# A change to a kernel

A Trainium2 kernel in Tile for eight cores. Each change is traced through the code before it is run; then its result is given, and at the end why.

## The inputs

From the reference program:

~~~python
kernel_name = 'mk_seq_postln_d1_jaxref_r4_a90ee1'
~~~

The reference program's inputs, by name, type and shape, before any split over the cores:

~~~text
L0_attn_x: bfloat16 [1, 4096, 512]
L0_attn_Wq: bfloat16 [2048, 512]
L0_attn_Wk: bfloat16 [512, 512]
L0_attn_Wv: bfloat16 [512, 512]
L0_attn_Wo: bfloat16 [512, 2048]
L0_ffn_SU_ug: bfloat16 [512]
L0_ffn_SU_dp: bfloat16 [2048]
L0_ffn_Wscale_ug: bfloat16 [4096]
L0_ffn_Wscale_dp: bfloat16 [512]
L0_ffn_W_up: bfloat16 [2048, 512]
L0_ffn_W_gate: bfloat16 [2048, 512]
L0_ffn_W_down: bfloat16 [512, 2048]
~~~

## The kernel

This version passes the check below.

~~~python
import numpy as np
import ml_dtypes
import concourse.bass as bass
import concourse.tile as tile
from concourse.libnrt import PhysicalAddress, get_dma_mask_from_physical, logical_to_physical_core_id
from concourse import mybir
BF = mybir.dt.bfloat16
F32 = mybir.dt.float32
ALU = mybir.AluOpType
ACT = mybir.ActivationFunctionType
ALL = ("core_a", "core_b", "hbm")
GROUP = [list(range(8))]
def input_shard_spec():
    return {
        "L0_attn_x": (None, ALL, None),
        "L0_attn_Wq": (ALL, None),
        "L0_attn_Wo": (None, ALL),
        "L0_ffn_Wscale_dp": (ALL,),
        "L0_ffn_W_up": (ALL, None),
        "L0_ffn_W_gate": (ALL, None),
        "L0_ffn_W_down": (ALL, None),
    }
def _hadamard(n):
    h = np.array([[1.0]])
    while h.shape[0] < n:
        h = np.block([[h, h], [h, -h]])
    return h
def _tables():
    bf = ml_dtypes.bfloat16
    ident = np.eye(128)
    h128 = _hadamard(128)
    t4 = np.kron(np.eye(32), _hadamard(4))
    t16 = np.kron(np.eye(8), _hadamard(16))
    kk = np.arange(128)
    mask = np.tile((kk[:, None] <= kk[None, :]).astype(np.float64), (1, 4))
    consts = np.concatenate([ident, h128, t4, t16, mask], axis=1).astype(bf)
    inv = 1.0 / 10000.0 ** (np.arange(0, 128, 2, dtype=np.float32) / 128)
    ang = np.arange(4096, dtype=np.float32)[:, None] * inv.astype(np.float32)
    cos = np.concatenate([np.cos(ang), np.cos(ang)], 1).T
    sin = np.concatenate([-np.sin(ang), np.sin(ang)], 1).T
    rope = np.stack([cos, sin], 1).reshape(128, 2, 8, 512).transpose(2, 0, 1, 3)
    rope = np.ascontiguousarray(rope).astype(bf)
    pre = np.zeros((8, 128, 7, 128))
    for r in range(8):
        for s in range(r):
            pre[r, :, s, :] = np.eye(128)
    return consts, rope, pre.astype(bf)
def kernel(tc, ins, outs):
    nc = tc.nc
    out = outs[0]
    consts_np, rope_np, pre_np = _tables()
    d_const = nc.inline_tensor(consts_np, "k_consts")
    d_rope = nc.inline_tensor(rope_np, "k_rope")
    d_pre = nc.inline_tensor(pre_np, "k_pre")
    pid = nc.sync.partition_id()
    x = ins["L0_attn_x"]
    EPS = 1e-6
    LN_EPS = 1e-5
    ET = mybir.EngineType
    ALL_ENG = {ET.PE, ET.SP, ET.Activation, ET.DVE, ET.Pool}
    def after(inst, *deps, sync=True):
        cls = mybir.DependencyClass.Sync if sync else mybir.DependencyClass.NoSync
        for d in deps:
            tc.add_manual_dep(
                inst.ins, d.ins.name, mybir.DependencyInfo(cls, mybir.DependencyReason.DATA), reason="order"
            )
    from contextlib import ExitStack
    with ExitStack() as st:
        P = st.enter_context(tc.sbuf_pool(name="per", bufs=1))
        W2 = st.enter_context(tc.sbuf_pool(name="tmp", bufs=2))
        A3 = st.enter_context(tc.sbuf_pool(name="att", bufs=3))
        PS = st.enter_context(tc.psum_pool(name="ps", bufs=4))
        PS2 = st.enter_context(tc.psum_pool(name="ps2", bufs=2))
        def ptile(shape, dt, name):
            return P.tile(shape, dt, name=name)
        ident_t = ptile([128, 128], BF, "ident")
        consts = ptile([128, 896], BF, "consts")
        rope = ptile([128, 2, 512], BF, "rope")
        preI = ptile([128, 7, 128], BF, "preI")
        x_nat = ptile([128, 4, 512], BF, "x_nat")
        xT = ptile([128, 4, 512], BF, "xT")
        kfT = ptile([128, 4, 512], BF, "kfT")
        va = ptile([128, 4, 4, 130], BF, "va")
        Sj = ptile([128, 4, 4, 130], BF, "Sj")
        s_tot = ptile([128, 520], BF, "s_tot")
        kf = ptile([128, 4, 4, 128], BF, "kf")
        x1 = kf[:].rearrange("p a b c -> p a (b c)")
        x1T = xT
        neghalf = ptile([128, 1], F32, "neghalf")
        WQ = ptile([128, 8, 1024], BF, "WQ")
        WO = ptile([128, 8, 1024], BF, "WO")
        WUG = ptile([128, 8, 2048], BF, "WUG")
        WD = ptile([128, 8, 1024], BF, "WD")
        S_all = ptile([128, 8, 520], BF, "S_all")
        kvw = ptile([128, 16, 512], BF, "kvw")
        Yv = [WQ[:, :, 0:512], WQ[:, :, 512:1024], kvw[:, 0:8, :], kvw[:, 8:16, :]]
        nat52 = ptile([64, 128], BF, "nat52")
        fsc = ptile([128, 52], F32, "fsc")
        fcg = ptile([128, 16], F32, "fcg")
        fcu = ptile([128, 16], F32, "fcu")
        fsu = ptile([128, 4], F32, "fsu")
        q_cm = st.enter_context(ExitStack())
        N = q_cm.enter_context(tc.sbuf_pool(name="nat", bufs=1))
        QT = q_cm.enter_context(tc.sbuf_pool(name="qtmp", bufs=4))
        wk_nat, wv_nat, wkT, wvT = (kvw[:, 4 * i : 4 * i + 4, :] for i in range(4))
        wq_nat = N.tile([128, 2, 512], BF, name="wq_nat")
        shq = N.tile([128, 1024], BF, name="shq")
        wo_nat = N.tile([128, 4, 256], BF, name="wo_nat")
        wu_nat = N.tile([128, 8, 128], BF, name="wu_nat")
        wg_nat = N.tile([128, 8, 128], BF, name="wg_nat")
        wd_nat = wq_nat[:].rearrange("p a (b c) -> p (a b) c", b=4)
        sho = shq
        shug = N.tile([128, 2048], BF, name="shug")
        shd = wo_nat[:].rearrange("p a b -> p (a b)")
        wdr = N.tile([128, 64], BF, name="wdr")
        cc = st.enter_context(
            tc.collective(
                replica_groups=GROUP,
                shared_outs=[t[:] for t in (WQ, WO, WUG, WD, S_all, kvw)],
                sems=9,
            )
        )
        sems = list(cc.sems)
        def gather(dst, src, sem, dep=()):
            inc = cc.remote_dma_broadcast_einops(dst, src, remote_sem=sem, repeat="R p f -> S p R f")
            for d in dep:
                after(cc.last_trigger, d)
            cc.wait_inc(sem, inc, acquire=[dst])
            return cc.last_trigger
        wsc = ins["L0_ffn_Wscale_ug"]
        def flat_p(ap):
            return ap.rearrange("(c p) -> c p", p=128)
        nc.scalar.dma_start(out=ident_t[:], in_=d_const[:, 0:128])
        xv = x[0].rearrange("(j p) f -> p j f", p=128)
        for h in range(2):
            nc.sync.dma_start(out=x_nat[:, 2 * h : 2 * h + 2, :], in_=xv[:, 2 * h : 2 * h + 2, :])
        nc.sync.dma_start(out=wk_nat, in_=ins["L0_attn_Wk"].rearrange("(j p) f -> p j f", p=128))
        nc.sync.dma_start(out=wq_nat[:], in_=ins["L0_attn_Wq"].rearrange("(j p) f -> p j f", p=128))
        nc.sync.dma_start(out=wv_nat, in_=ins["L0_attn_Wv"].rearrange("(j p) f -> p j f", p=128))
        nc.sync.dma_start(out=rope[:], in_=d_rope[bass.ds(pid, 1)].rearrange("o p t f -> (o p) t f"))
        def load_fold(t, n):
            flat = ins[n].rearrange("a (c p) -> (a c) p", p=128)
            nc.sync.dma_start(out=t, in_=flat.rearrange("(g q) p -> q g p", q=128))
        def load_late(i):
            if i == 1:
                nc.sync.dma_start(out=wo_nat[:], in_=ins["L0_attn_Wo"].rearrange("(j p) f -> p j f", p=128))
                nc.sync.dma_start(out=consts[:], in_=d_const[:, 128:1024])
                load_fold(wd_nat, "L0_ffn_W_down")
            elif i == 2:
                nc.sync.dma_start(out=preI[:], in_=d_pre[bass.ds(pid, 1)].rearrange("o p s e -> (o p) s e"))
                nc.sync.dma_start(
                    out=wdr[:], in_=ins["L0_ffn_Wscale_dp"][:].unsqueeze(0).broadcast_to([128, 64])
                )
            elif i == 3:
                load_fold(wu_nat[:], "L0_ffn_W_up")
            elif i == 4:
                load_fold(wg_nat[:], "L0_ffn_W_gate")
            elif i == 5:
                nc.sync.dma_start(out=nat52[0:32, :], in_=flat_p(wsc[:]))
                nc.sync.dma_start(out=nat52[32:48, :], in_=flat_p(ins["L0_ffn_SU_dp"][:]))
                nc.sync.dma_start(out=nat52[48:52, :], in_=flat_p(ins["L0_ffn_SU_ug"][:]))
        ident = ident_t[:]
        h128 = consts[:, 0:128]
        t4 = consts[:, 128:256]
        t16 = consts[:, 256:384]
        mask = consts[:, 384:896]
        cos = rope[:, 0, :]
        sin = rope[:, 1, :]
        nc.gpsimd.memset(va[:, :, :, 128:130], 1.0)
        nc.gpsimd.memset(neghalf[:], -0.5)
        def mm():
            return PS.tile([128, 512], F32, name="mm")
        def transpose_to(dst, blocks, eng):
            pt = PS.tile([128, 1024], BF, name="mm")
            for i, b in enumerate(blocks):
                nc.tensor.transpose(pt[:, i * 128 : (i + 1) * 128], b, ident)
            src = pt[:, : 128 * len(blocks)]
            if len(dst.shape) == 3:
                src = src.rearrange("p (a b) -> p a b", a=dst.shape[1])
            return nc.vector.tensor_copy(dst, src) if eng == "v" else nc.scalar.copy(dst, src)
        st.enter_context(tc.manual_schedule(engines=ALL_ENG))
        def to_t(src, dst):
            for half in range(2):
                js = (2 * half, 2 * half + 1)
                transpose_to(
                    dst[:, :, half * 256 : (half + 1) * 256],
                    [src[:, j, k * 128 : (k + 1) * 128] for k in range(4) for j in js],
                    "sv"[half],
                )
        to_t(x_nat, xT)
        to_t(wk_nat, wkT)
        for half in range(2):
            transpose_to(
                shq[:].rearrange("p (k r) -> p k r", k=4)[:, 2 * half : 2 * half + 2, :],
                [wq_nat[:, j, k * 128 : (k + 1) * 128] for k in (2 * half, 2 * half + 1) for j in range(2)],
                "sv"[half],
            )
        wq_inc = cc.remote_dma_broadcast_einops(
            WQ[:, :, 0:768], shq[:, 0:768], remote_sem=sems[0], repeat="R p f -> S p R f"
        )
        qf = ptile([128, 16, 512], BF, "qf")
        cb = cos.unsqueeze(1).broadcast_to([128, 2, 512])
        sb = sin.unsqueeze(1).broadcast_to([128, 2, 512])
        late_i = [0]
        feat = []
        def send_wq_rest(dep):
            inc = cc.remote_dma_broadcast_einops(
                WQ[:, :, 768:1024], shq[:, 768:1024], remote_sem=sems[0], repeat="R p f -> S p R f"
            )
            after(cc.last_trigger, dep)
            cc.wait_inc(sems[0], wq_inc + inc, acquire=[WQ[:]])
        def stage_a(hook=None):
            g = len(feat)
            raw = QT.tile([128, 2, 512], BF, name="raw")
            for i in range(2):
                ps = mm()
                for k in range(4):
                    if g < 2:
                        w = wkT[:, k, (2 * g + i) * 128 : (2 * g + i + 1) * 128]
                    else:
                        w = WQ[:, g - 2, :].rearrange("p (k r) -> p k r", k=4)[:, k, i * 128 : (i + 1) * 128]
                    nc.tensor.matmul(ps[:], w, xT[:, k, :], start=(k == 0), stop=(k == 3))
                cp = nc.scalar.copy(raw[:, i, :], ps[:])
                if hook is not None:
                    hook(i)
            t1 = QT.tile([128, 2, 512], BF, name="t1")
            rot = QT.tile([128, 2, 512], BF, name="rot")
            nc.sync.dma_start(out=rot[0:64], in_=raw[64:128])
            swap = nc.sync.dma_start(out=rot[64:128], in_=raw[0:64])
            if g == 0:
                send_wq_rest(cp)
            load_late(late_i[0])
            late_i[0] += 1
            if g in POOL_COS:
                nc.gpsimd.tensor_tensor(t1[:], raw[:], cb, ALU.mult)
            feat.append((raw, t1, rot))
            born.append(now[0])
            return swap
        POOL_COS = (1, 2, 4, 6, 8)
        now = [0]
        born = []
        def tick():
            now[0] += 1
            for g, b in enumerate(born):
                age = now[0] - b
                if age == 2:
                    stage_b(g)
                elif age == 3:
                    stage_e(g)
                elif age == 4:
                    stage_c(g)
        def stage_b(g):
            raw, t1, rot = feat[g]
            if g not in POOL_COS:
                nc.vector.tensor_tensor(t1[:], raw[:], cb, ALU.mult)
            nc.vector.tensor_tensor(rot[:], rot[:], sb, ALU.mult)
            nc.vector.tensor_tensor(t1[:], t1[:], rot[:], ALU.add)
        def stage_e(g):
            raw, t1, rot = feat[g]
            nc.scalar.activation(rot[:], t1[:], ACT.Exp)
            nc.gpsimd.tensor_scalar(raw[:], t1[:], 1.0, 1.0, ALU.mult, ALU.add)
        def stage_c(g):
            raw, t1, rot = feat[g]
            dst = kfT[:, 2 * g : 2 * g + 2, :] if g < 2 else qf[:, 2 * g - 4 : 2 * g - 2, :]
            nc.vector.tensor_scalar(rot[:], rot[:], 1.0, None, ALU.min)
            nc.vector.tensor_tensor(dst, rot[:], raw[:], ALU.max)
        def fold_a(w_nat, tm, half):
            p1 = mm()
            for g in range(4):
                nc.tensor.matmul(p1[:, g * 128 : (g + 1) * 128], w_nat[:, half * 4 + g, :], tm, start=True, stop=True)
            m = W2.tile([128, 512], BF, name="foldm")
            nc.scalar.copy(m[:], p1[:])
            return m
        def fold_b(m, evac, half):
            p2 = mm()
            nc.tensor.matmul(p2[:], h128, m[:], start=True, stop=True)
            evac(half, p2)
        def evac_ug(which):
            def f(half, p2):
                o = shug[:].rearrange("p (w c r) -> p w c r", w=2, c=4)[:, which, :, half * 128 : (half + 1) * 128]
                nc.scalar.copy(o, p2[:].rearrange("p (r c) -> p c r", c=4))
            return f
        def evac_d(half, p2):
            o = shd.rearrange("p (c o) -> p c o", c=16)[:, :, half * 32 : (half + 1) * 32]
            wr = wdr[:, half * 32 : (half + 1) * 32].unsqueeze(1).broadcast_to([128, 16, 32])
            nc.vector.tensor_tensor(o, p2[:].rearrange("p (o c) -> p c o", c=16), wr, ALU.mult)
        folds = [(wd_nat, t16, evac_d, h) for h in range(2)]
        folds += [(wu_nat, t4, evac_ug(0), h) for h in range(2)]
        folds += [(wg_nat, t4, evac_ug(1), h) for h in range(2)]
        prev = []
        def fold(n):
            for _ in range(n):
                cur = None
                if folds:
                    w, tm, ev, h = folds.pop(0)
                    cur = (fold_a(w, tm, h), ev, h)
                if prev:
                    fold_b(*prev.pop())
                if cur is not None:
                    prev.append(cur)
        def transp_kf(jj):
            transpose_to(
                kf[:, 2 * jj : 2 * jj + 2, :, :].rearrange("p a b c -> p (a b c)"),
                [kfT[:, kv, j * 128 : (j + 1) * 128] for j in (2 * jj, 2 * jj + 1) for kv in range(4)],
                "sv"[jj],
            )
        stp = PS2.tile([128, 2, 512], F32, name="num")
        def local_state(j):
            for kv in range(4):
                nc.tensor.matmul(
                    stp[:, kv // 2, (kv % 2) * 256 : (kv % 2) * 256 + 130],
                    kf[:, j, kv, :],
                    va[:, j, kv, :],
                    start=(j == 0 and kv % 2 == 0),
                    stop=True,
                    skip_group_check=True,
                )
            sv = stp[:].rearrange("p b (t w) -> p (b t) w", w=256)[:, :, 0:130]
            if j < 3:
                nc.scalar.copy(Sj[:, j + 1], sv)
            else:
                nc.vector.tensor_copy(s_tot[:].rearrange("p (a b) -> p a b", a=4), sv)
        def v_proj(js):
            for j in js:
                ps = mm()
                for k in range(4):
                    nc.tensor.matmul(ps[:], xT[:, k, j * 128 : (j + 1) * 128], wvT[:, k, :], start=(k == 0), stop=(k == 3))
                nc.scalar.copy(va[:, j, :, 0:128], ps[:].rearrange("p (a b) -> p a b", a=4))
        def send_s():
            inc = cc.remote_dma_broadcast_einops(S_all[:], s_tot[:], remote_sem=sems[1], repeat="R p f -> S p R f")
            cc.wait_inc(sems[1], inc, acquire=[S_all[:]])
        wo_inc = []
        def send_wo(n=1):
            q = len(wo_inc) * 256
            wo_inc.append(
                cc.remote_dma_broadcast_einops(
                    WO[:, :, q : q + 256], sho[:, q : q + 256], remote_sem=sems[2], repeat="R p f -> S p R f"
                )
            )
            if len(wo_inc) == 4:
                cc.wait_inc(sems[2], sum(wo_inc), acquire=[WO[:]])
        def ffn_scales():
            pt = PS.tile([128, 1024], BF, name="mm")
            nc.tensor.transpose(pt[:, 0:52], nat52[0:52, :], ident[0:52, 0:52])
            nc.vector.tensor_copy(fsc[:], pt[:, 0:52])
            nc.gpsimd.tensor_scalar(fcg[:], fsc[:, 16:32], 0.5, 1.0, ALU.mult, ALU.mult)
            nc.gpsimd.tensor_tensor(fcu[:], fsc[:, 0:16], fsc[:, 16:32], ALU.mult)
            nc.gpsimd.tensor_tensor(fcu[:], fcu[:], fsc[:, 32:48], ALU.mult)
            nc.gpsimd.tensor_scalar(fcu[:], fcu[:], float(0.5 / np.sqrt(2048.0)), 1.0, ALU.mult, ALU.mult)
            nc.gpsimd.tensor_scalar(fsu[:], fsc[:, 48:52], float(1.0 / np.sqrt(512.0)), 1.0, ALU.mult, ALU.mult)
        def prefix():
            pp = PS2.tile([128, 2, 512], F32, name="num")
            for b in range(2):
                for r in range(7):
                    nc.tensor.matmul(
                        pp[:, b, 0:260],
                        preI[:, r, :],
                        S_all[:, r, b * 260 : (b + 1) * 260],
                        start=(r == 0),
                        stop=(r == 6),
                    )
            nc.scalar.copy(Sj[:, 0].rearrange("p (b a) w -> p b (a w)", b=2), pp[:, :, 0:260])
        def add_prefix():
            for j in range(1, 4):
                nc.gpsimd.tensor_tensor(Sj[:, j], Sj[:, 0], Sj[:, j], ALU.add)
        stage_a()
        to_t(wv_nat, wvT)
        tick()
        stage_a()
        tick()
        v_proj((0, 1))
        tick()
        v_proj((2, 3))
        tick()
        stage_a()
        tick()
        stage_a()
        transpose_to(
            sho[:].rearrange("p (c o) -> p c o", c=2),
            [wo_nat[:, j, c * 128 : (c + 1) * 128] for c in range(2) for j in range(4)],
            "s",
        )
        tick()
        transp_kf(0)
        transp_kf(1)
        stage_a(hook=lambda i: local_state(i))
        tick()
        stage_a(hook=lambda i: local_state(2 + i))
        send_s()
        tick()
        stage_a()
        send_wo()
        tick()
        stage_a()
        send_wo()
        tick()
        def layernorm(ps, res, dst):
            s = W2.tile([128, 512], F32, name="ln_s")
            nc.vector.tensor_tensor(s[:], ps[:], res, ALU.add)
            rs2 = W2.tile([128, 1], F32, name="ln_rs2")
            mv = W2.tile([128, 2], F32, name="ln_mv")
            def stats():
                bs = W2.tile([128, 6], F32, name="ln_bs")
                nc.vector.bn_stats(bs[:], s[:])
                nc.vector.bn_aggr(mv[:], bs[:])
                rs = W2.tile([128, 1], F32, name="ln_rs")
                nc.vector.tensor_scalar(rs[:], mv[:, 1:2], LN_EPS, None, ALU.add)
                nc.gpsimd.tensor_tensor(rs2[:], rs[:], neghalf[:], ALU.pow)
            def finish():
                nc.vector.tensor_scalar(dst, s[:], mv[:, 0:1], rs2[:], ALU.subtract, ALU.mult)
            return [stats, finish]
        st_sc, st_num, st_nT, st_po = {}, {}, {}, {}
        def tsl(j):
            return slice(j * 128, (j + 1) * 128)
        def step_s(u):
            j, kv = divmod(u, 4)
            ps = mm()
            nc.tensor.matmul(ps[:], kfT[:, kv, tsl(j)], qf[:, 4 * kv : 4 * kv + 4, tsl(j)], start=True, stop=True)
            sc = A3.tile([128, 4, 128], BF, name="sc")
            nc.vector.tensor_tensor(sc[:].rearrange("p a b -> p (a b)"), ps[:], mask, ALU.mult)
            st_sc[u] = sc
        def step_n(u):
            j, kv = divmod(u, 4)
            sc = st_sc.pop(u)
            num = PS2.tile([128, 2, 512], F32, name="num")
            for i in range(4):
                o = num[:, i // 2, (i % 2) * 256 : (i % 2) * 256 + 129]
                nc.tensor.matmul(
                    o, qf[:, 4 * kv + i, tsl(j)], Sj[:, j, kv, 0:129], start=True, stop=False, skip_group_check=True
                )
                nc.tensor.matmul(o, sc[:, i, :], va[:, j, kv, 0:129], start=False, stop=True, skip_group_check=True)
            nv = num[:].rearrange("p b (t w) -> p (b t) w", w=256)
            rd = A3.tile([128, 4, 1], F32, name="rd")
            nc.vector.tensor_scalar(rd[:], nv[:, :, 128:129], EPS, None, ALU.add)
            rd2 = A3.tile([128, 4, 1], F32, name="rd2")
            nc.vector.reciprocal(rd2[:], rd[:])
            nm = A3.tile([128, 4, 128], BF, name="nm")
            if kv % 2:
                nc.vector.tensor_tensor(nm[:], nv[:, :, 0:128], rd2[:].broadcast_to([128, 4, 128]), ALU.mult)
            else:
                for i in range(4):
                    nc.scalar.activation(nm[:, i, :], nv[:, i, 0:128], ACT.Copy, scale=rd2[:, i, :])
            st_num[u] = nm
        def step_t(u):
            nm = st_num.pop(u)
            nT = A3.tile([128, 4, 128], BF, name="nT")
            transpose_to(nT[:].rearrange("p a b -> p (a b)"), [nm[:, i, :] for i in range(4)], "s")
            st_nT[u] = nT
        def step_w(u):
            j, kv = divmod(u, 4)
            nT = st_nT.pop(u)
            if kv == 0:
                st_po[j] = mm()
            po = st_po[j]
            for i in range(4):
                h = 4 * kv + i
                nc.tensor.matmul(
                    po[:],
                    nT[:, i, :],
                    WO[:, h // 2, (h % 2) * 512 : (h % 2 + 1) * 512],
                    start=(h == 0),
                    stop=(h == 15),
                )
            if kv == 3:
                return layernorm(po, x_nat[:, j, :], x1[:, j, :])
            return []
        def step_x(j):
            pt = PS.tile([128, 8, 128], BF, name="mm")
            for k in range(4):
                nc.tensor.transpose(pt[:, k, 0:128], x1[:, j, k * 128 : (k + 1) * 128], ident)
            nc.vector.tensor_tensor(
                x1T[:, :, tsl(j)], pt[:, 0:4, :], fsu[:].unsqueeze(2).broadcast_to([128, 4, 128]), ALU.mult
            )
        hT = qf
        def gate_up(half, R):
            hs = slice(half * 256, (half + 1) * 256)
            wr = WUG[:, R, :].rearrange("p (w c r) -> p w c r", w=2, c=4)
            if R % 2:
                gu = [mm()[:].rearrange("p (b t) -> p b t", b=2) for _ in range(2)]
            else:
                gp = PS2.tile([128, 2, 2, 256], F32, name="num")
                gu = [gp[:, 0], gp[:, 1]]
            for which in (1, 0):
                for b in range(2):
                    for k in range(4):
                        nc.tensor.matmul(
                            gu[1 - which][:, b, :],
                            wr[:, which, k, b * 128 : (b + 1) * 128],
                            x1T[:, k, hs],
                            start=(k == 0),
                            stop=(k == 3),
                            skip_group_check=True,
                        )
            th = QT.tile([128, 2, 256], F32, name="t1")
            for b in range(2):
                nc.scalar.activation(
                    th[:, b, :], gu[0][:, b, :], ACT.Tanh, scale=fcg[:, 2 * R + b : 2 * R + b + 1]
                )
            sg = QT.tile([128, 1024], BF, name="raw")[:, 0:512].rearrange("p (a b) -> p a b", a=2)
            nc.vector.scalar_tensor_tensor(sg, th[:], 1.0, gu[0], ALU.add, ALU.mult)
            for b in range(2):
                nc.vector.scalar_tensor_tensor(
                    hT[:, 2 * R + b, hs],
                    gu[1][:, b, :],
                    fcu[:, 2 * R + b : 2 * R + b + 1],
                    sg[:, b, :],
                    ALU.mult,
                    ALU.mult,
                )
        def route(arm, rank):
            phys = logical_to_physical_core_id(arm.logical - arm.logical % 8 + rank, arm.node_id_4)
            return PhysicalAddress.from_phys(phys, node_id=arm.node_id_4), phys
        def send_to_rank0(dst, src, sem):
            for arm in tc.SwitchCoreId([ET.Pool]):
                me = arm.logical % 8
                pa, phys = route(arm, 0)
                cc.remote_dma(
                    dst[:, me, :],
                    src,
                    remote_sem=sem,
                    pid=pa.pnc,
                    routing_id=pa.rid,
                    dma_engine_mask=get_dma_mask_from_physical(int(arm) % 128, phys),
                )
                if me == 0:
                    total = 0
                    for r in range(8):
                        _, other = route(arm, r)
                        total += get_dma_mask_from_physical(other, phys).bit_count()
                    cc.wait_inc(sem, total, acquire=[dst])
        def down(j):
            pd = mm()
            for c in range(16):
                nc.tensor.matmul(
                    pd[:], hT[:, c, tsl(j)], WD[:, :, c * 64 : (c + 1) * 64], start=(c == 0), stop=(c == 15)
                )
            y = QT.tile([128, 1024], BF, name="rot")[:, 0:512]
            stats, ln = layernorm(pd, x1[:, j, :], y)
            def fin():
                ln()
                if j < 2:
                    inc = cc.remote_dma_broadcast_einops(Yv[j], y, remote_sem=sems[5 + j], repeat="R p f -> S p R f")
                    cc.wait_inc(sems[5 + j], inc, acquire=[Yv[j]])
                else:
                    send_to_rank0(Yv[j], y, sems[5 + j])
                ov = out[0].rearrange("(r j p) f -> j r p f", r=8, j=4)[j]
                nc.sync.dma_start(out=ov.rearrange("r p f -> p r f"), in_=Yv[j])
            return stats, fin
        todo = []
        nfold = [0]
        done = set()
        def do(what):
            if what in done:
                return
            done.add(what)
            k, u = what
            if not 0 <= u < 16:
                return
            if k == "S":
                step_s(u)
            elif k == "N":
                step_n(u)
            elif k == "T":
                step_t(u)
            elif k == "W":
                todo.extend(step_w(u))
        def do_fold():
            fold(1)
            nfold[0] += 1
            if nfold[0] == 3:
                gather(WD[:], shd, sems[4])
            elif nfold[0] == 7:
                gather(WUG[:], shug[:], sems[3])
        prefix()
        stage_a()
        send_wo()
        do(("S", 0))
        tick()
        stage_a()
        send_wo()
        do(("N", 0))
        do(("S", 1))
        tick()
        do(("T", 0))
        do(("N", 1))
        do_fold()
        tick()
        do(("W", 0))
        do(("S", 2))
        do_fold()
        do(("T", 1))
        tick()
        add_prefix()
        do(("N", 2))
        do(("W", 1))
        do_fold()
        tick()
        do(("S", 3))
        do_fold()
        do(("T", 2))
        ffn_scales()
        for u in range(4, 16 + 5):
            do(("S", u))
            do(("N", u - 2))
            if todo:
                todo.pop(0)()
            do(("T", u - 4))
            do(("W", u - 5))
            if nfold[0] < 7:
                do_fold()
            if u >= 11 and (u - 11) % 4 == 0:
                step_x((u - 11) // 4)
            if u == 20:
                todo.pop(0)()
            if u >= 16:
                gate_up(0, u - 16)
        todo.pop(0)()
        gate_up(0, 5)
        gate_up(0, 6)
        step_x(3)
        gate_up(0, 7)
        gate_up(1, 0)
        gate_up(1, 1)
        stats, fin = down(0)
        gate_up(1, 2)
        stats()
        gate_up(1, 3)
        fin()
        stats, fin = down(1)
        gate_up(1, 4)
        stats()
        gate_up(1, 5)
        fin()
        gate_up(1, 6)
        gate_up(1, 7)
        for j in (2, 3):
            stats, fin = down(j)
            stats()
            fin()
~~~

## The check

Each version is built for the chip and then run in the instruction-level simulator with its race detector on. The run must end, and the outputs must be finite and agree with the reference within bounds. A version can fail by a data race, a semaphore race, a deadlock, NaN or inf, wrong values, a read of memory that it has not written, or a refusal by the build. The simulator fills memory that was never written with NaN and refuses most reads of bytes that still belong to an earlier tile. Tile gives a tile its slot at its first write; tiles of one tag take their slots in the order in which the code first writes them, while other ready work may be reordered; a deadlock over slots is found when the kernel is built. The race detector takes semaphore waits and drains, with what follows from them, as order. Queue order serves between TensorE's matmuls and transposes, except in the row-tile case below; on another engine it does not order a compute instruction's write after an earlier compute instruction's read, whatever the distance. It also counts as data races, when nothing orders them, two engines on one PSUM bank and 32-partition quadrant, reads included; two matmuls from different row tiles of one tiling mode into one bank and quadrant; and two Pool instructions in which different Q7 cores both read or both write the same 16 partitions, the cores being counted from each operand's start partition. A wait on an engine's compute instruction covers its earlier compute instructions. Most reads of SBUF or PSUM bytes last written under another tensor's name are refused, padding included.

## Change 1, to the kernel above

~~~diff
--- before.py
+++ after.py
@@ -130,32 +130,33 @@
         wsc = ins["L0_ffn_Wscale_ug"]
         def flat_p(ap):
             return ap.rearrange("(c p) -> c p", p=128)
-        nc.scalar.dma_start(out=ident_t[:], in_=d_const[:, 0:128])
-        xv = x[0].rearrange("(j p) f -> p j f", p=128)
-        for h in range(2):
-            nc.sync.dma_start(out=x_nat[:, 2 * h : 2 * h + 2, :], in_=xv[:, 2 * h : 2 * h + 2, :])
-        nc.sync.dma_start(out=wk_nat, in_=ins["L0_attn_Wk"].rearrange("(j p) f -> p j f", p=128))
-        nc.sync.dma_start(out=wq_nat[:], in_=ins["L0_attn_Wq"].rearrange("(j p) f -> p j f", p=128))
-        nc.sync.dma_start(out=wv_nat, in_=ins["L0_attn_Wv"].rearrange("(j p) f -> p j f", p=128))
+        nc.sync.dma_start(out=ident_t[:], in_=d_const[:, 0:128])
+        nc.scalar.dma_start(out=wq_nat[:], in_=ins["L0_attn_Wq"].rearrange("(j p) f -> p j f", p=128))
+        nc.sync.dma_start(out=x_nat[:], in_=x[0].rearrange("(j p) f -> p j f", p=128))
+        nc.scalar.dma_start(out=wk_nat, in_=ins["L0_attn_Wk"].rearrange("(j p) f -> p j f", p=128))
         nc.sync.dma_start(out=rope[:], in_=d_rope[bass.ds(pid, 1)].rearrange("o p t f -> (o p) t f"))
+        def load_wv():
+            return nc.sync.dma_start(out=wv_nat, in_=ins["L0_attn_Wv"].rearrange("(j p) f -> p j f", p=128))
         def load_fold(t, n):
             flat = ins[n].rearrange("a (c p) -> (a c) p", p=128)
             nc.sync.dma_start(out=t, in_=flat.rearrange("(g q) p -> q g p", q=128))
         def load_late(i):
             if i == 1:
+                load_wv()
+            elif i == 2:
                 nc.sync.dma_start(out=wo_nat[:], in_=ins["L0_attn_Wo"].rearrange("(j p) f -> p j f", p=128))
                 nc.sync.dma_start(out=consts[:], in_=d_const[:, 128:1024])
-                load_fold(wd_nat, "L0_ffn_W_down")
-            elif i == 2:
+            elif i == 3:
                 nc.sync.dma_start(out=preI[:], in_=d_pre[bass.ds(pid, 1)].rearrange("o p s e -> (o p) s e"))
                 nc.sync.dma_start(
                     out=wdr[:], in_=ins["L0_ffn_Wscale_dp"][:].unsqueeze(0).broadcast_to([128, 64])
                 )
-            elif i == 3:
+            elif i == 4:
+                load_fold(wd_nat, "L0_ffn_W_down")
+            elif i == 5:
                 load_fold(wu_nat[:], "L0_ffn_W_up")
-            elif i == 4:
+            elif i == 6:
                 load_fold(wg_nat[:], "L0_ffn_W_gate")
-            elif i == 5:
                 nc.sync.dma_start(out=nat52[0:32, :], in_=flat_p(wsc[:]))
                 nc.sync.dma_start(out=nat52[32:48, :], in_=flat_p(ins["L0_ffn_SU_dp"][:]))
                 nc.sync.dma_start(out=nat52[48:52, :], in_=flat_p(ins["L0_ffn_SU_ug"][:]))
@@ -175,40 +176,34 @@
             for i, b in enumerate(blocks):
                 nc.tensor.transpose(pt[:, i * 128 : (i + 1) * 128], b, ident)
             src = pt[:, : 128 * len(blocks)]
-            if len(dst.shape) == 3:
-                src = src.rearrange("p (a b) -> p a b", a=dst.shape[1])
             return nc.vector.tensor_copy(dst, src) if eng == "v" else nc.scalar.copy(dst, src)
         st.enter_context(tc.manual_schedule(engines=ALL_ENG))
-        def to_t(src, dst):
-            for half in range(2):
-                js = (2 * half, 2 * half + 1)
-                transpose_to(
-                    dst[:, :, half * 256 : (half + 1) * 256],
-                    [src[:, j, k * 128 : (k + 1) * 128] for k in range(4) for j in js],
-                    "sv"[half],
-                )
-        to_t(x_nat, xT)
-        to_t(wk_nat, wkT)
         for half in range(2):
             transpose_to(
                 shq[:].rearrange("p (k r) -> p k r", k=4)[:, 2 * half : 2 * half + 2, :],
                 [wq_nat[:, j, k * 128 : (k + 1) * 128] for k in (2 * half, 2 * half + 1) for j in range(2)],
                 "sv"[half],
             )
-        wq_inc = cc.remote_dma_broadcast_einops(
-            WQ[:, :, 0:768], shq[:, 0:768], remote_sem=sems[0], repeat="R p f -> S p R f"
-        )
+        gather(WQ[:], shq[:], sems[0])
+        def to_t(src, dst):
+            r = []
+            for half in range(2):
+                ks = (2 * half, 2 * half + 1)
+                r.append(
+                    transpose_to(
+                        dst[:, 2 * half : 2 * half + 2, :],
+                        [src[:, j, k * 128 : (k + 1) * 128] for k in ks for j in range(4)],
+                        "sv"[half],
+                    )
+                )
+            return r
+        to_t(x_nat, xT)
+        to_t(wk_nat, wkT)
         qf = ptile([128, 16, 512], BF, "qf")
         cb = cos.unsqueeze(1).broadcast_to([128, 2, 512])
         sb = sin.unsqueeze(1).broadcast_to([128, 2, 512])
         late_i = [0]
         feat = []
-        def send_wq_rest(dep):
-            inc = cc.remote_dma_broadcast_einops(
-                WQ[:, :, 768:1024], shq[:, 768:1024], remote_sem=sems[0], repeat="R p f -> S p R f"
-            )
-            after(cc.last_trigger, dep)
-            cc.wait_inc(sems[0], wq_inc + inc, acquire=[WQ[:]])
         def stage_a(hook=None):
             g = len(feat)
             raw = QT.tile([128, 2, 512], BF, name="raw")
@@ -220,22 +215,19 @@
                     else:
                         w = WQ[:, g - 2, :].rearrange("p (k r) -> p k r", k=4)[:, k, i * 128 : (i + 1) * 128]
                     nc.tensor.matmul(ps[:], w, xT[:, k, :], start=(k == 0), stop=(k == 3))
-                cp = nc.scalar.copy(raw[:, i, :], ps[:])
+                nc.scalar.copy(raw[:, i, :], ps[:])
                 if hook is not None:
                     hook(i)
             t1 = QT.tile([128, 2, 512], BF, name="t1")
             rot = QT.tile([128, 2, 512], BF, name="rot")
             nc.sync.dma_start(out=rot[0:64], in_=raw[64:128])
-            swap = nc.sync.dma_start(out=rot[64:128], in_=raw[0:64])
-            if g == 0:
-                send_wq_rest(cp)
+            nc.sync.dma_start(out=rot[64:128], in_=raw[0:64])
             load_late(late_i[0])
             late_i[0] += 1
             if g in POOL_COS:
                 nc.gpsimd.tensor_tensor(t1[:], raw[:], cb, ALU.mult)
             feat.append((raw, t1, rot))
             born.append(now[0])
-            return swap
         POOL_COS = (1, 2, 4, 6, 8)
         now = [0]
         born = []
@@ -364,32 +356,29 @@
             for j in range(1, 4):
                 nc.gpsimd.tensor_tensor(Sj[:, j], Sj[:, 0], Sj[:, j], ALU.add)
         stage_a()
+        tick()
+        stage_a()
+        tick()
+        stage_a()
+        tick()
         to_t(wv_nat, wvT)
-        tick()
         stage_a()
         tick()
         v_proj((0, 1))
+        stage_a()
         tick()
         v_proj((2, 3))
-        tick()
-        stage_a()
-        tick()
-        stage_a()
+        transp_kf(0)
+        transp_kf(1)
+        stage_a(hook=lambda i: local_state(i))
+        tick()
         transpose_to(
             sho[:].rearrange("p (c o) -> p c o", c=2),
             [wo_nat[:, j, c * 128 : (c + 1) * 128] for c in range(2) for j in range(4)],
             "s",
         )
-        tick()
-        transp_kf(0)
-        transp_kf(1)
-        stage_a(hook=lambda i: local_state(i))
-        tick()
         stage_a(hook=lambda i: local_state(2 + i))
         send_s()
-        tick()
-        stage_a()
-        send_wo()
         tick()
         stage_a()
         send_wo()
~~~

### Trace

1. The diff, hunk by hunk.
   - Loads: `ident_t` moves to the sync queue. `wq_nat` and `wk_nat` move to the scalar queue. `x_nat` becomes one DMA. `wv_nat` moves into `load_late(1)`, and the other late loads shift to i = 2..6.
   - `transpose_to`: the 3-D rearrangement of `src` goes away.
   - WQ: one `gather(WQ[:], shq[:], sems[0])` replaces two broadcasts, `send_wq_rest` and its wait. `to_t` now takes two k and four j per call.
   - `stage_a`: `cp`, `swap` and the call to `send_wq_rest` go.
   - Schedule: stages g0..g7, `v_proj`, `transp_kf`, the `sho` transpose and `local_state` are reordered. One `tick(); stage_a(); send_wo()` group is deleted after `send_s()`.

2. Loads. `wv_nat` is written by `load_late(1)` inside the second `stage_a`. `to_t(wv_nat, wvT)` comes after the third, so the load is traced first. `consts` comes at g2 and its first reader is `fold_a`, after g9. `wo_nat` comes at g2 and the `sho` transpose just before g6. `preI` and `wdr` come at g3, for `prefix` and `evac_d`. `wd_nat` is a view of `wq_nat`, loaded at g4, after the `wq_nat` transposes; the folds start after g9. `wu_nat` comes at g5, `wg_nat` and `nat52` at g6, while `ffn_scales` runs much later. Ten stages call `load_late` with 0..9, so every branch runs. Tile orders these local accesses. Closed.

3. Transposes. In the new `to_t`, half 0 uses k = 0,1 and j = 0..3. Block i = 4*(k%2)+j fills columns 128*i, and `dst[:, 0:2, :]` expects k-major, then 512 tokens, so the order agrees: 8 blocks × 128 = 1024 = 2 × 512. For `shq` it is 2 k × 2 j × 128 = 512 = 2 × 256. `sho` is 2 × 512.
   Is a 2-D `[128, 1024]` source into a 3-D `[128, 2, 512]` destination refused? Both have 1024 elements per partition, and each of these destinations is contiguous. The matmuls take a `[128, 4, 128]` operand into a `[128, 512]` output, but that is another instruction. The Trainium skill does not say what the builder's copy demands about rank. This stays a possible build refusal, not an established one.

4. WQ gather. `gather` sends 1024 columns from each rank into `WQ[:, R, :]` and waits for exactly `inc` with `acquire=[dst]`. That is one send and one wait on `sems[0]`, so the count is not shared with the removed pair. Each core triggers before it waits, so no cycle arises. The first reader is g2's `WQ[:, g - 2, :]`, after the acquire. `shq` is rewritten as `sho` only before g6, and Tile has the DMA's read on record. Closed by the acquire in `gather`.

5. Stage ages. Counting calls: g0, g1, g2, g3, g4 (after `v_proj((0, 1))`), g5 (hook 0,1), g6 (hook 2,3), g7, then g8 and g9 after `prefix()`. Ten stages with born = 0..9 fill the 16 heads of `qf`.
   - `QT` has four slots. g4's `raw` is first written after tick 4, which ran `stage_c(0)`, the last reader of slot 0. g5 follows tick 5 and `stage_c(1)`. No slot cycle.
   - `kfT` is complete at tick 5, and `transp_kf(0)` follows tick 5.
   - `va` for j = 0..3 is written by the two `v_proj` calls, both before `local_state(0)` in g5's hook.
   - `step_s(0)` at count 8 needs g2, g3 (ticks 6, 7). `step_s(1)` at 9 needs g4, g5 (8, 9). `step_s(2)` at 11 needs g6, g7 (10, 11). `step_s(3)` at 13 needs g8, g9 (12, 13). All are met exactly.

6. State exchange. `local_state` runs j = 0,1 in g5 and 2,3 in g6. `s_tot` is written at j = 3 and `send_s()` follows. The wait on `sems[1]` and acquire of `S_all` stand before `prefix`. Closed.

7. WO sends. Each `send_wo()` does `q = len(wo_inc) * 256` and sends `WO[:, :, q : q + 256]` with `sems[2]`. The only wait is under `if len(wo_inc) == 4:`. How many calls remain?
   Before the change: two after `send_s()`, one with g8, one with g9, making 4. After it: one with g7, one with g8, one with g9. The `n=1` argument is unused, and no other caller exists in the printed code.
   So `len(wo_inc)` ends at 3 and q takes 0, 256 and 512. `cc.wait_inc(sems[2], sum(wo_inc), acquire=[WO[:]])` is never emitted, and `WO[:, :, 768:1024]` is never sent by any rank.

8. Readers of WO. `step_w(0)` runs kv = 0. At h = 0 it reads `WO[:, 0, 0:512]`, which is quarters 0 and 1 of rank 0's share. At h = 1 it reads `WO[:, 0, 512:1024]`, which includes columns 768:1024.
   - h = 0: those bytes come by remote DMA. Does another wait order their arrival? `sems[0]` was satisfied by WQ traffic and `sems[1]` by the state broadcast, both sent before `send_wo`. `sems[3]` and `sems[4]` are waited for folds: the `sems[4]` gather is triggered at the third `do_fold`, after `do(("W", 0))`. The Trainium skill's DMA page says nothing orders two DMAs except the completion semaphore, so arrival of some other broadcast would not help either. The matmul and the incoming write have no order between them.
   - h = 1: 256 of its 512 columns hold the fill of unwritten memory, NaN, on every schedule.
   Could local dependency tracking alone cover h = 0? The local core's own trigger does not complete the other ranks' writes; only the increments on `sems[2]` report those, and no instruction waits on them.

9. Remaining places. `sho` itself is still fully written, and its last 256 columns are simply unread. `WUG`, `WD` and the `Yv` exchanges keep their sends and waits. `kvw` reuse by `Yv[2]`, `Yv[3]` is far later. The moved `v_proj` and `transp_kf` use the same `mm` tag with four slots, each evacuated at once.

10. Weighing. The deleted group took one of four `send_wo` calls with it. Two certain faults follow: every read of WO is unordered with the remote writes, and the last quarter is never written. The first matmul of `step_w(0)`, h = 0, meets the missing wait; the next, h = 1, meets the unwritten columns. By that order a data race on WO is forecast first. An unwritten read or NaN is the nearest alternative, and the rank mismatch in the copies a lesser build risk.

Verdict before the run: it fails with a data race (chance of passing: 4 in 100).

### Result

The version failed with a data race.

~~~text
concourse.bass_interp.WorkerRaceCondition: Worker process crashed during simulation: 1 (exit code 1), 2 (exit code 1), 3 (exit code 1), 4 (exit code 1), 5 (exit code 1), 6 (exit code 1), 7 (exit code 1), 8 (exit code 1)
Worker 1 raised bass_rust.RaceCondition: Multi-core race on WO_124: prior op issued by core 0, current op issued by core 0 (detected on core 0)
READ(WO_124) without proper synchronization with prior op WRITE(WO_124) that updates collective_2_88 to 2, but this READ only waited on collective_2_88 >= 0.
Prior Instruction I-495 :  PL RemoteDMABroadcastHostgenTriggerAnt out=[dt.bfloat16@WO_124_set:[[8192, 128], [1024, 8], [1, 256]]] in=[dt.bfloat16@shq_141_set:[[1024, 128], [1, 256]]] contiguous_bytes=512 remote_sem=103 remote_sem_name=collective_2_88 local_sem_update=SyncUpdate(sync_type='semaphore', id=125, ant_name='DMAHOSTGEN3_88', update_mode='sem-add-imm', update_value=16, update_reg=None) src_stride_d=0 src_stride_i=262144 src_stride_j=0 dst_stride_s=2048 dst_stride_i=262144 dst_stride_j=0 dim_i=128 dim_j=1 dst_shared=False cce=0 cce_dtype=0 replica_group_size=8 port_peer_only=False  lay [cut]
Current Instruction I-631 :  PE Matmult wait:S[DMAHOSTGEN0_88]>=32 out=[dt.float32@mm_630_set:[[512, 128], [1, 512]]] in=[dt.bfloat16@WO_124_set:[[8192, 128], [1, 512]], dt.bfloat16@nT_594_set:[[512, 128], [1, 128]]] start_tensor_calc=True stop_tensor_calc=False tile_size=(128, 128) tile_position=(0, 0) ldweights=False  layer=timed_kernel
Prior Instruction Traceback:
File "kernel.py", line 384, in kernel
send_wo()
File "kernel.py", line 328, in send_wo
cc.remote_dma_broadcast_einops(
~~~

## Trying a fix

Steps 7 and 8 found it: I-495, printed from `send_wo()` at line 384, writes `WO_124` for `collective_2_88` (2 per sender); I-631 reads [1, 512] at >= 0, having waited only on `DMAHOSTGEN0_88`. The repair supplies the fourth call, after `sho` is filled and before `step_w(0)`.

~~~diff
--- before.py
+++ after.py
@@ -381,4 +381,5 @@
         send_s()
         tick()
+        send_wo()
         stage_a()
         send_wo()
~~~

Four calls run again, so q takes 0, 256, 512 and 768, and the fourth, beside g9, announces the sum of four counts and acquires `WO[:]` before `step_w(0)` reads it. The added call follows the `sho` transpose, so its source is complete. Stages and ticks stay ten deep. The message reached a WO matmul, so the build accepted the rank-mismatched copies. What remains is a fault later than I-631 that this race hid, which seems unlikely. Chance of passing: 90 in 100.

The patched version passed the check.

The run confirms the recount: with four calls the wait is declared and the version passes in the simulator, though the patched version was not run on a chip. The patch cures the fault, since the last quarter is also sent, and keeps every hunk of the change except the lost send. By the code the added call could stand elsewhere after the `sho` transpose and before `step_w(0)`. The other hunks passed only together, and none was tested alone. The try's "ten deep" holds for the stages only: the code calls `tick()` thirteen times, and the patch changes neither count.

## Why change 1 failed

The deciding rule is settled from the tools' source: `cc.wait_inc`, as called here, is a declaration, and this core's later accesses to the acquired buffers wait for its count. The Trainium skill's page "DMA: Bandwidth & Descriptors" agrees that only full completion shows arrival. Before the change four calls met `len(wo_inc) == 4`, which declared the sum for `WO[:]` and covered all 1024 columns; after it the three calls never meet that test, so nothing is declared for `WO[:]` and I-631 waits for none of the sends' counts.

On a chip this is harmful: nothing holds the matmul for arriving data, and a quarter of each rank's WO share is never sent.

The trace in hindsight. The forecast was right; steps 7 and 8 decided it. Step 2 has a slip: "its first reader is `fold_a`, after g9". `mask` is a slice of `consts` too, and `step_s(0)` reads it after g8, before the first `do_fold()`; the load at g2 still precedes it, so nothing follows from the slip. Step 5 is loose in two places: eight stages, g2 to g9, fill the heads of `qf`, since g0 and g1 fill `kfT`, and `step_s(0)` has one tick to spare rather than being met exactly; neither changes the outcome. Step 3's doubt about a 2-D source into a 3-D destination is settled: the kernel built, and the patched version passed with those copies. Step 8's second fault, the unwritten columns 768:1024, never showed in a run, since the race stopped it first; the patched version sends them.

To carry over. When a schedule edit deletes or moves calls whose running count triggers a wait, recount them against the test (`len(wo_inc) == 4` here) and check that the slices they send still cover the whole buffer.
